# A change to a kernel

A Trainium2 kernel in raw Bass. Each change is traced through the code before it is run; then its result is given, and at the end why.

## The inputs

From the reference program:

~~~python
kernel_name = 'mk_seq_preln_d1_jaxref_r8_a2981b'
_drawn_inputs = setup_inputs
def setup_inputs(seed: int=0):
    np.random.seed(seed)
    _w = jnp.asarray
    def _L0_attn_setup():
        import jax, jax.numpy as jnp
        import numpy as np
        D_K, D_MODEL, NUM_HEADS = (64, 128, 16)
        def _xavier(key, shape):
            fan_in, fan_out = (shape[-2], shape[-1])
            limit = float(np.sqrt(6.0 / (fan_in + fan_out)))
            return jax.random.uniform(key, shape, jnp.float32, -limit, limit)
        key = jax.random.key(seed)
        kx, kq, kk, kv, ko = jax.random.split(key, 5)
        x = jax.random.normal(kx, (2, 256, D_MODEL), dtype=jnp.float32)
        w_q = _xavier(kq, (NUM_HEADS, D_MODEL, D_K))
        w_k = _xavier(kk, (NUM_HEADS, D_MODEL, D_K))
        w_v = _xavier(kv, (NUM_HEADS, D_MODEL, D_K))
        w_o = _xavier(ko, (NUM_HEADS * D_K, D_MODEL))
        return {'x': x, 'w_q': w_q, 'w_k': w_k, 'w_v': w_v, 'w_o': w_o}
    _L0_attn_in = _L0_attn_setup()
    def _L0_ffn_setup():
        import math
        import jax, jax.numpy as jnp
        import numpy as np
        B, S, D, F, E = (8, 256, 128, 512, 8)
        CAPACITY_FACTOR = 1.0
        key = jax.random.key(seed)
        k1, k2, k3, k4 = jax.random.split(key, 4)
        x = jax.random.normal(k1, (B, S, D), dtype=jnp.float32)
        Wr = jax.random.normal(k2, (D, E), dtype=jnp.float32) * (1.0 / math.sqrt(D))
        W1 = jax.random.normal(k3, (E, D, F), dtype=jnp.float32) * (1.0 / math.sqrt(D))
        W2 = jax.random.normal(k4, (E, F, D), dtype=jnp.float32) * (1.0 / math.sqrt(F))
        return {'x': x, 'Wr': Wr, 'W1': W1, 'W2': W2}
    _L0_ffn_in = _L0_ffn_setup()
    _d = {'L0_attn_x': _L0_attn_in['x'], 'L0_attn_w_q': _L0_attn_in['w_q'], 'L0_attn_w_k': _L0_attn_in['w_k'], 'L0_attn_w_v': _L0_attn_in['w_v'], 'L0_attn_w_o': _L0_attn_in['w_o'], 'L0_ffn_Wr': _L0_ffn_in['Wr'], 'L0_ffn_W1': _L0_ffn_in['W1'], 'L0_ffn_W2': _L0_ffn_in['W2']}
    _x0 = _d['L0_attn_x']
    _d['L0_attn_x'] = jax.random.normal(jax.random.fold_in(jax.random.key(seed), 1), (4, 1024, 128), dtype=_x0.dtype)
    del _x0
    return _d
def setup_inputs(seed=0):
    import zlib
    import numpy as np
    out = dict(_drawn_inputs(seed))
    spreads = {}
    factors = {}
    for name, (base, spread) in spreads.items():
        noise = np.random.default_rng([zlib.crc32(name.encode()), seed]).standard_normal(out[name].shape)
        drawn = base * np.exp(spread * noise) if base else spread * noise
        out[name] = jnp.asarray(drawn.astype(out[name].dtype))
    for name, factor in factors.items():
        out[name] = (out[name] * factor).astype(out[name].dtype)
    return out
~~~

## The kernel

This version passes the check below. Parts that the changes do not touch are left out, as marked.

~~~python
from contextlib import ExitStack
import concourse.bass as bass
from concourse import mybir
F32 = mybir.dt.float32
F32R = mybir.dt.float32r
I32 = mybir.dt.int32
U32 = mybir.dt.uint32
BF16 = mybir.dt.bfloat16
ALU = mybir.AluOpType
ACT = mybir.ActivationFunctionType
AX_X = mybir.AxisListType.X
P = 128
HALF = 512
EPS = 1e-5
OCTS = 4
def block_kernel(nc, x_in, w_q, w_k, w_v, w_o, w_r, w_1, w_2, out):
    B, S, D = x_in.shape
    H, _, DK = w_q.shape
    E, _, F = w_1.shape
# ... lines 20 to 22 left out
    KT = S // P
    HT = HALF // P
# ... lines 25 to 29 left out
    ST = CAP // P
    SCALE = 1.0 / float(DK) ** 0.5
    KC = DK + 1
# ... lines 33 to 40 left out
    W = D + 2
    slots_d = nc.dram_tensor("tokens_by_slot", (E * CAP, W), F32, kind="Internal").ap()
    out_rows = out.rearrange("b s d -> (b s) d")
    with ExitStack() as ctx:
        def sb(name, shape, dt=F32):
            return ctx.enter_context(nc.sbuf_tensor(name, shape, dt))
        def sem(name):
            return ctx.enter_context(nc.semaphore(name))
        x2 = sb("x2", [P, TT * W])[:, :].rearrange("p (t w) -> p t w", w=W)
        ring = sb("ring", [P, KT * S])
# ... lines 51 to 68 left out
        with ExitStack() as later:
            def sb_later(name, shape, dt=F32):
                return later.enter_context(nc.sbuf_tensor(name, shape, dt))
# ... lines 72 to 78 left out
        keysA = [[sb(f"keysA{i}{p}", [P, S], F32R) for p in range(2)] for i in range(2)]
        queriesA = [[sb(f"queriesA{i}{p}", [P, S], F32R) for p in range(2)] for i in range(2)]
        keysB = [[sb(f"keysB{i}{p}", [KC, S], F32R) for p in range(2)] for i in range(2)]
        queriesB = [[sb(f"queriesB{i}{p}", [KC, S], F32R) for p in range(2)] for i in range(2)]
        hT = sb("hT", [P, T])
        h2T = hT[:, 0:S]
        wst = [sb(f"wst{i}", [P, 6 * DK]) for i in range(2)]
        wo = [sb(f"wo{i}", [P, D]) for i in range(3)]
        h_high, h_low = (sb(n, [P, S], F32R) for n in ("h_high", "h_low"))
        w_high, w_low = ([sb(f"{n}{i}", [P, 4 * DK], F32R) for i in range(2)] for n in ("w_high", "w_low"))
        qk_high, qk_rest = ([sb(f"{n}{i}", [P, HALF], F32R) for i in range(2)] for n in ("qk_high", "qk_rest"))
        V = [sb(f"V{i}", [P, KT * P]) for i in range(2)]
        acc = [sb(f"acc{i}", [P, S]) for i in range(2)]
# ... lines 92 to 94 left out
        mxw = [sb(f"mxw{i}", [P, 2 * HT]) for i in range(2)]
        mxt = [sb(f"mxt{i}", [2 * HT, P], F32R) for i in range(2)]
        ones = sb("ones", [P, DK])
        XE = min(E, KT * S // (ST * W))
        def xe(e):
            at = (e % XE) * ST * W
            return ring[:, at:at + ST * W].rearrange("p (n w) -> p n w", w=W)
        def P_tile(kt, p):
            at = (2 * kt + p) * HALF
            return ring[:, at:at + HALF]
        def P_both(kt):
            return ring[:, kt * S:(kt + 1) * S]
        ps_w = ctx.enter_context(nc.psum_tensor("ps_w", [P, 2 * S], F32))
# ... lines 108 to 119 stand in the diff
        first_placed = [sem(f"first_placed{g}") for g in range(2)]
        x_loaded = [sem(f"x_loaded{b}") for b in range(B)]
        w_loaded = [sem(f"w_loaded{i}") for i in range(2)]
        wo_loaded = [sem(f"wo_loaded{i}") for i in range(3)]
# ... lines 124 to 138 left out
        qk_done = sem("qk_done")
# ... lines 140 to 146 left out
        m_done = [sem(f"m_done{p}") for p in range(2)]
        maxed = sem("maxed")
        c_turned = sem("c_turned")
        c_copied = sem("c_copied")
# ... lines 151 to 207 left out
        def turn_bank(b, g):
            return ps_s[g] if b == 0 else lent_turn
        def sums_bank(j, h):
            return lent_qk if (j, h) == (LAST, 0) else ps_s[2]
        end_heads = [[[lent_max, lent_turn]] * 2, [[lent_max, lent_turn], ps_s[0:2]]]
        end_sums = [lent_qk, ps_z]
        end_turns = [lent_qk, lent_max]
        centre_bank = [ps_s[0], ps_s[1], ps_s[2], ps_z]
# ... lines 216 to 225 stand in the diff
        CLEAR_FROM, CLEARED = 3, 2 * P
        LAST = PAIRS - 1
        def joint(j):
            return j < LAST - 1
# ... lines 230 to 250 left out
        def part_of(u):
            b, t0, nt = ROUTED[u]
            return slice(b * QT + t0, b * QT + t0 + nt)
# ... lines 254 to 262 left out
        def _(sp):
# ... lines 264 to 268 left out
            def load_weights(j, par):
                hp = j % HP
                view = wst[par][:, 0:4 * DK].rearrange("p (h t k) -> p h t k", h=2, t=2)
                if j == 0:
                    view = wst[par][:, 0:4 * DK].rearrange("p (t h k) -> p h t k", h=2, t=2)
                sp.dma_start(view[:, :, 0, :], wq_d[:, 2 * hp:2 * hp + 2, :]).then_inc(w_loaded[par], 16)
                sp.dma_start(view[:, :, 1, :], wk_d[:, 2 * hp:2 * hp + 2, :]).then_inc(w_loaded[par], 16)
                sp.dma_start(wst[par][:, 4 * DK:6 * DK].rearrange("p (h k) -> p h k", h=2),
# ... lines 277 to 282 left out
            load_weights(1, 1)
            load_wo(0)
            load_wo(1)
            load_tokens(2)
# ... lines 287 to 311 stand in the diff
                sp.dma_start(queriesB[0][1][0:DK, c].bitcast(F32),
                             first_rest_q[DK:P, c].bitcast(F32)).then_inc(first_placed[1], 16)
            def place(j, par, use):
                half, p = divmod(use, 2)
                c = slice(half * HALF, (half + 1) * HALF)
                s = use % 2
                upper_rows, lower_rows = slice(0, DK), slice(DK, P)
                hi, lo = (upper_rows, lower_rows) if p == 0 else (lower_rows, upper_rows)
                q, k = qk_high[s][0:DK, :].bitcast(F32), qk_high[s][DK:P, :].bitcast(F32)
                sp.wait_ge(qk_cast, 4 * (j - 1) + use + 1)
                if use < 3:
                    sp.dma_start(keysA[par][p][hi, c].bitcast(F32), k).then_inc(high_placed[s], 16)
                sp.dma_start(queriesA[par][p][hi, c].bitcast(F32), q).then_inc(high_placed[s], 16)
                sp.dma_start(queriesA[par][p][lo, c].bitcast(F32), q).then_inc(high_placed[s], 16)
                sp.dma_start(keysB[par][p][0:DK, c].bitcast(F32), k).then_inc(high_placed[s], 16)
                sp.wait_ge(qk_low, 4 * (j - 1) + use + 1)
                sp.dma_start(keysA[par][p][lo, c].bitcast(F32),
                             qk_rest[s][DK:P, :].bitcast(F32)).then_inc(low_placed[s], 16)
                sp.dma_start(queriesB[par][p][0:DK, c].bitcast(F32),
                             qk_rest[s][0:DK, :].bitcast(F32)).then_inc(low_placed[s], 16)
            def place_max(j, par, h):
                sp.wait_ge(c_copied, 2 * j + h + 1)
                for p in range(2):
                    sp.dma_start(queriesB[par][p][DK:KC, h * HALF:(h + 1) * HALF].bitcast(F32)
                                 .rearrange("o (t q) -> o t q", q=P),
                                 mxt[h][p * HT:(p + 1) * HT, :].bitcast(F32)).then_inc(c_placed, 16)
            def spread_sums(j):
                sp.wait_ge(recip_done, 4 * sums_no(j, 1))
                for h in range(2):
                    if j > 0:
                        sp.wait_ge(z_ready, 2 * (j - 1) + h + 1)
                    for p in range(2):
                        made = sums[p * DK + h * DK // 2:p * DK + (h + 1) * DK // 2, :]
                        for k in range(2):
                            sp.dma_start(by_sums[h][p * DK + k * DK // 2:p * DK + (k + 1) * DK // 2, :], made
                                         ).then_inc(spread[h], 16)
            def pair(j, par, b):
# ... lines 349 to 357 stand in the diff
                    load_weights(j + 2, par)
                if not last:
                    if not known(j, 0):
                        sp.wait_ge(scores_ready, 2 * UNITS * j)
                    for use in range(2 if known(j, 0) else 0, 4):
                        place(j + 1, nxt, use)
                if known(j, 0):
                    load_tokens(3)
                place_max(j, par, 1)
# ... lines 367 to 371 left out
                if not last:
                    place_max(j + 1, nxt, 0)
# ... lines 374 to 400 left out
        def _(pool):
# ... lines 402 to 409 left out
            for n in range(4):
                if n > 0:
                    pool.wait_ge(keys_filled, n)
                pool.memset(keysB[n // 2][n % 2][DK:KC, :].bitcast(F32), -1.0).then_inc(keys_filled, 1)
# ... lines 414 to 430 left out
                then(pool.tensor_tensor(y, y, t, ALU.mult))
                then(pool.tensor_tensor(t, moments[:, n, :, 0], y, ALU.mult))
                pool.tensor_scalar(t, t, -1.0, 0.0, ALU.mult, ALU.add).then_inc(root_ready, 1)
# ... lines 434 to 446 stand in the diff
                          channel_multiplier=1).then_inc(row_numbers, 1)
            def scatter(u, tiles):
                b, t0, nt = ROUTED[u]
# ... lines 450 to 458 left out
            def split_low_weights(j, par):
                pool.wait_ge(w_high_split, j - 1)
                pool.tensor_tensor(w_low[par][:, :], wst[par][:, 0:4 * DK], w_high[par][:, :].bitcast(F32),
                                   ALU.subtract).then_inc(w_low_split, 1)
            def split_low_tokens(b, g):
                pool.wait_ge(high_split, 2 * b + g + 1)
                c, at = slice(g * HALF, (g + 1) * HALF), b * S + g * HALF
                pool.tensor_tensor(h_low[:, c], hT[:, at:at + HALF], h_high[:, c].bitcast(F32),
                                   ALU.subtract).then_inc(low_split, 1)
# ... lines 468 to 509 left out
        def _(act):
            def copy_hT(b, g):
                n = 2 * b + g
                act.wait_ge(h_turned, n + 1)
                act.activation(hT[:, n * HALF:(n + 1) * HALF], turn_bank(b, g),
                               ACT.Copy).then_inc(hT_ready, 1)
            for g in range(2):
                copy_hT(0, g)
            def copy_h2T(b, g):
# ... lines 519 to 521 left out
                act.activation(h2T[:, g * HALF:(g + 1) * HALF], lent_turn, ACT.Copy).then_inc(h2T_ready, 1)
# ... lines 523 to 526 left out
            def normalise(n, b, g, tile, done):
# ... lines 528 to 531 left out
                ins.then_inc(done, 1)
# ... lines 533 to 537 left out
            def end_copy(h, k):
                at = (2 * h + k) * 2 * P
                act.wait_ge(end_turned, 2 * h + k + 1)
                act.activation(h2T[:, at:at + 2 * P], end_turns[k][:, 0:2 * P], ACT.Copy).then_inc(end_copied, 1)
            def copy_wr():
                act.wait_ge(wr_made, 1)
                act.activation(wr_c[:, :], lent_turn[:, 0:E], ACT.Copy).then_inc(wr_ready, 1)
            def clear_slots(n):
                act.wait_ge(blank_ready, 2)
# ... lines 547 to 556 stand in the diff
                if not (known(j, 1) and use < 2):
                    act.wait_ge(high_placed[s], (112 if s else 128) * (j - 1) + 64 * (use // 2))
                    act.wait_ge(qk_low, 4 * (j - 1) + use - 1)
                act.wait_ge(qk_done, 4 * j + use + 1)
                if use == 3:
                    act.activation(keysA[par][1][DK:P, HALF:S], bank[DK:P, :], ACT.Copy).then_inc(key_direct, 1)
                act.activation(qk_high[s][:, :], bank, ACT.Copy).then_inc(qk_cast, 1)
            def split_high_weights(j, par):
                act.wait_ge(w_loaded[par], 48 * (j // 2) + 48)
                act.activation(w_high[par][:, :], wst[par][:, 0:4 * DK], ACT.Copy).then_inc(w_high_split, 1)
            def split_high_tokens(b, g):
                act.wait_ge(hT_ready, 2 * b + g + 1)
                if b > 0:
                    act.wait_ge(qk_done, 4 * HP * b - 2 + 2 * g)
                c, at = slice(g * HALF, (g + 1) * HALF), b * S + g * HALF
                act.activation(h_high[:, c], hT[:, at:at + HALF], ACT.Copy).then_inc(high_split, 1)
            def copy_v(j, par, half, bank):
                act.wait_ge(v_done, 2 * j + half + 1)
                act.activation(V[par][:, half * HALF:(half + 1) * HALF], bank,
                               ACT.Copy).then_inc(v_copied, 1)
            def copy_max(j, h, bank):
                act.wait_ge(c_turned, 2 * j + h + 1)
                act.activation(mxt[h][:, :], bank[0:2 * HT, 0:P], ACT.Copy).then_inc(c_copied, 1)
            def copy_z(j, h):
# ... lines 581 to 583 left out
                act.activation(z[j % 2][h][:, :], ps_z[:, :], ACT.Copy).then_inc(z_copied, 1)
            def copy_sums_out(j, h):
# ... lines 586 to 588 left out
                elif (j, h) in ((LAST - 1, 1), (LAST, 0)):
                    act.wait_ge(z_ready, 2 * j + h)
                elif j > 0:
                    for g in range(2):
                        act.wait_ge(spread[g], 64 * j)
                act.activation(sums[:, :], sums_bank(j, h), ACT.Copy).then_inc(sums_copied, 1)
            def unit(j, oct, k):
# ... lines 596 to 601 left out
                act.activation(P_tile(kt, p), ps_s[k % 3][:, :], ACT.Exp, scale=SCALE).then_inc(exp_done, 1)
            def pair(j, par, b):
                nxt = 1 - par
                last = known(j, LAST)
                for oct in range(OCTS):
# ... lines 607 to 618 left out
                    elif oct < 2 and not last:
                        cast_qk(j + 1, nxt, 2 + oct)
# ... lines 621 to 624 left out
                    if oct in (0, 2) and not last:
                        copy_v(j + 1, nxt, oct // 2, lent_out)
                    if known(j, 0) and oct == 0:
                        cast_qk(1, 1, 2)
                    if oct == 1:
                        copy_max(j, 1, lent_max)
                    if oct == 3 and not last:
                        copy_max(j + 1, 0, lent_max)
# ... lines 633 to 644 left out
                    if early(j, 0) is not None and oct < 2:
                        first_norm(early(j, 0), oct)
                    if CLEAR_FROM <= j < CLEAR_FROM + E * CAP // CLEARED // OCTS:
                        clear_slots(OCTS * (j - CLEAR_FROM) + oct)
# ... lines 649 to 664 stand in the diff
            end_copy(0, 1)
            copy_z(LAST, 1)
            shares(B - 1)
            copy_sums_out(LAST, 1)
# ... lines 669 to 671 left out
            for e in range(E):
                act.wait_ge(w1_centred, e + 1)
                act.activation(w1_high[:, e * F:(e + 1) * F], centre_bank[e % 4], ACT.Copy).then_inc(w1_split, 1)
            def high_tokens(e):
# ... lines 676 to 678 left out
                act.activation(xeT_high[e % 2][:, :], ps_t[e % 2], ACT.Copy).then_inc(xeT_split, 1)
            ps_t = [lent_qk, lent_turn]
            high_tokens(0)
            for e in range(E):
                if e >= 2:
                    act.wait_ge(down_done, ST * (e - 1))
                for c in range(1, FC, 2):
                    act.wait_ge(up_done, e * FC + c + 1)
                    act.activation(rT[e % 2][:, c * HALF:(c + 1) * HALF], ps_s[1][:, :],
# ... lines 688 to 691 left out
        def _(dve):
# ... lines 693 to 724 left out
            def first_norm(g):
                for t in range(g * HT, (g + 1) * HT):
                    ins = dve.tensor_scalar(h_tok(0)[:, t, :], x_tile(0, t), moments[:, 0, t, 0:1],
                                            roots[:, 0, 1, t:t + 1], ALU.subtract, ALU.mult)
# ... lines 729 to 731 left out
            inverse_root(0, slice(0, QT))
# ... lines 733 to 742 left out
            def choose(u, bank):
# ... lines 744 to 748 left out
                then(dve.tensor_reduce(top, made, AX_X, ALU.max))
                dve.tensor_tensor(ex[:, t, :], made, wide(top, nt), ALU.subtract)
# ... lines 751 to 753 left out
                then(dve.tensor_reduce(first_e, marked, AX_X, ALU.min))
                dve.tensor_tensor(hot_of(u).rearrange("p (t e) -> p t e", e=E), marked, wide(first_e, nt),
                                  ALU.is_equal).then_inc(onehot_ready, 1)
            def add_totals(u):
                dve.wait_ge(onehot_ready, u + 1)
                with nc.allow_low_precision(reason="counts of at most eight tiles are exact"):
                    dve.tensor_reduce(totals[:, u, :], hot_of(u).rearrange("p (t e) -> p e t", e=E), AX_X,
                                      ALU.add).then_inc(totals_ready, 1)
            def find_slots(u, bank):
# ... lines 763 to 768 left out
                then(dve.tensor_reduce(rank, kept, AX_X, ALU.add))
# ... lines 770 to 774 left out
            def find_shares(u):
# ... lines 776 to 778 left out
                then(dve.tensor_reduce(total, ex[:, part_of(u), :], AX_X, ALU.add))
# ... lines 780 to 783 left out
            def low_qk(j, use):
                s = use % 2
                if not (j == 1 and use < 2):
                    dve.wait_ge(low_placed[s], 32 * (2 * (j - 1) + use // 2))
# ... lines 788 to 801 stand in the diff
                dve.reciprocal(sums[:, c], sums[:, c]).then_inc(recip_done, 1)
            def scale_z(j, h):
                if joint(j):
# ... lines 805 to 810 left out
            def add_out(j, h, bank):
                b = j // HP
                dve.wait_ge(wo_done, out_no(j, h))
                at = x_tiles(b, h * HT, HT)
                dve.tensor_tensor(at, bank.rearrange("p (t d) -> p t d", d=D), at, ALU.add).then_inc(wo_added, 1)
            def end_half(h):
# ... lines 817 to 821 left out
                for k in range(2):
                    tiles = range(h * HT + 2 * k, h * HT + 2 * k + 2)
                    dve.wait_ge(end_out, HT if h == 0 else tiles[-1] + 1)
                    for t in tiles:
                        c = slice((t - h * HT) * P, (t - h * HT + 1) * P)
# ... lines 827 to 830 left out
                    for t in tiles:
                        c = slice((t - h * HT) * P, (t - h * HT + 1) * P)
# ... lines 833 to 842 left out
            def end_root(h):
                n, c = 2 * B - 1, slice(h * HT, (h + 1) * HT)
# ... lines 845 to 849 left out
            def end_root_done(h):
                n, c = 2 * B - 1, slice(h * HT, (h + 1) * HT)
# ... lines 852 to 859 left out
            def pair(j, par, b):
                nxt = 1 - par
                first, last = known(j, 0), known(j, LAST)
                for oct in range(OCTS):
                    v = 8 * j + 6 + 2 * oct
                    h, qt = (1, 2) if oct == 0 else (0, 2 * oct - 2) if oct < 3 else (1, 0)
                    if not (last and oct >= 2):
                        vh, vqt = ((1, 1), (1, 3), (0, 1), (0, 3))[oct]
                        reduce_max(v - 1, vh, vqt, 1)
                        reduce_max(v - 1, vh, vqt, 0)
# ... lines 870 to 873 left out
                    if oct == 3 and known(j, LAST - 1):
                        recip(j, 0, 0)
                    if last and oct == 3:
# ... lines 877 to 883 stand in the diff
                        low_qk(j + 2, oct - 2)
                    if outputs(j, oct) is not None:
                        add_out(*outputs(j, oct), lent_out)
# ... lines 887 to 890 left out
                    if routed(j, "c") is not None and oct == 2:
                        choose(routed(j, "c"), lent_turn)
                        shift(routed(j, "c"))
                    if routed(j, "d") is not None and oct == 0:
                        find_slots(routed(j, "d"), lent_turn)
                    if not (last and oct >= 1):
                        if oct in (1, 3) and not (first and oct == 1):
                            dve.wait_ge(c_turned, 2 * j + (1 if oct == 1 else 2))
                        reduce_max(v, h, qt, 1)
                        reduce_max(v, h, qt, 0)
# ... lines 901 to 915 left out
                        add_totals(routed(j, "c"))
                    if routed(j, "d") is not None and oct == 0:
                        find_shares(routed(j, "d"))
# ... lines 919 to 931 stand in the diff
            choose(B - 1, lent_out)
            shift(B - 1)
            add_totals(B - 1)
# ... lines 935 to 943 left out
            ps_t = [lent_qk, lent_turn]
# ... lines 945 to 952 left out
            def low_tokens(e):
                dve.wait_ge(xeT_split, e + 1)
                dve.tensor_tensor(xeT_low[e % 2][:, :], ps_t[e % 2], xeT_high[e % 2][:, :].bitcast(F32),
                                  ALU.subtract).then_inc(xeT_ready, 1)
            for e in range(E):
                piece = slice(e * F, (e + 1) * F)
                dve.wait_ge(w1_split, e + 1)
                dve.tensor_tensor(w1_low[:, piece], centre_bank[e % 4], w1_high[:, piece].bitcast(F32),
                                  ALU.subtract).then_inc(w1_ready, 1)
            low_tokens(0)
            for e in range(E):
                if e >= 2:
                    dve.wait_ge(down_done, ST * (e - 1))
                for c in range(0, FC, 2):
                    dve.wait_ge(up_done, e * FC + c + 1)
                    dve.tensor_scalar(rT[e % 2][:, c * HALF:(c + 1) * HALF], ps_s[0][:, :], 0.0, None,
# ... lines 969 to 974 left out
        def _(pe):
            pe.wait_ge(consts, 3)
            pe.wait_ge(dve_consts, 4)
            def spin(times, bank=ps_z):
                for _ in range(times):
                    pe.matmul(bank[:, 0:P], ident[:, :], ident[:, :], start=True, stop=True)
            def turn_h(b, g):
                pe.wait_ge(h_ready, 2 * b + g + 1)
                for i in range(HT):
                    mm = pe.transpose(turn_bank(b, g)[:, i * P:(i + 1) * P], h_tok(b)[:, HT * g + i, :], ident[:, :])
                mm.then_inc(h_turned, 1)
            def project_qk(j, par, use, b):
                half, p = divmod(use, 2)
                w, c = slice(p * P, (p + 1) * P), slice(half * HALF, (half + 1) * HALF)
                bank = qk_bank(j, use)
                if known(j, 1):
                    pe.wait_ge(w_loaded[par], 48)
                    mm = pe.matmul(bank, wst[par][:, w], hT[:, c], start=True, stop=True)
                else:
# ... lines 994 to 997 left out
                    mm = pe.matmul(bank, w_high[par][:, w], h_high[:, c], start=False, stop=True)
                mm.then_inc(qk_done, 1)
            def project_v(j, par, half, b, bank):
                pe.wait_ge(w_loaded[par], 48 * (j // 2) + 48)
                for i in range(HT):
                    t = b * S + half * HALF + i * P
                    mm = pe.matmul(bank[:, i * P:(i + 1) * P], hT[:, t:t + P],
                                   wst[par][:, 4 * DK:6 * DK], start=True, stop=True)
                mm.then_inc(v_done, 1)
# ... lines 1007 to 1025 stand in the diff
                pe.wait_ge(key_direct, j)
            def later_highs_placed(j):
                pe.wait_ge(high_placed[1], 112 * j)
# ... lines 1029 to 1035 stand in the diff
                    for s in range(2):
                        pe.wait_ge(low_placed[s], 64 * j)
            def turn_max(j, h, bank):
                pe.wait_ge(maxed, 8 * (2 * j + h) + 8)
                pe.transpose(bank[0:2 * HT, 0:P], mxw[h][:, :], ident[:, :]).then_inc(c_turned, 1)
            def scores(j, par, oct, k):
# ... lines 1042 to 1044 left out
                if k == 0 and oct == 2 and j == 0:
                    pe.wait_ge(first_placed[1], 16 * 3)
# ... lines 1047 to 1053 left out
                c = slice(h * HALF, (h + 1) * HALF)
                t = slice(kt * P, (kt + 1) * P)
                pe.matmul(ps_s[k % 3][:, :], keysA[par][p][:, t], queriesA[par][p][:, c], start=True, stop=False)
                pe.matmul(ps_s[k % 3][:, :], keysB[par][p][:, t], queriesB[par][p][:, c], start=False,
                          stop=True).then_inc(scores_ready, 1)
            def values(j, par, oct):
# ... lines 1060 to 1067 stand in the diff
                    kt = 4 * (oct % 2) + i
                    pe.wait_ge(exp_done, 2 * UNITS * j + 8 * oct + 2 * i + 2)
                    for p in range(2):
                        mm = pe.matmul(ps_z[p * DK:(p + 1) * DK, :],
                                       V[par][:, kt * P + p * DK:kt * P + (p + 1) * DK], P_tile(kt, p),
                                       start=(kt == 0), stop=(kt == KT - 1))
                mm.then_inc(pv_done, 1)
            def sums_by_pe(j, h, tiles):
                for kt in tiles:
                    for p in range(2):
                        pe.matmul(sums_bank(j, h)[p * DK:(p + 1) * DK, :], ones[:, :], P_tile(kt, p),
                                  start=(kt == KT - LAST_BY_PE), stop=False)
            def softmax_sums(j, h, by_pe=0):
                bank = sums_bank(j, h)
                pe.wait_ge(summed, 7 * (2 * j + h) + 7 - by_pe)
                if joint(j):
                    for p in range(2):
                        for half in range(2):
                            at = p * DK + half * DK // 2
                            mm = pe.matmul(bank[at:at + DK // 2, :], ones[:, 0:DK // 2],
                                           acc[half][:, p * HALF:(p + 1) * HALF], start=True, stop=True)
                    mm.then_inc(sums_done, 1)
                    return
                for p in range(2):
                    mm = pe.matmul(bank[p * DK:(p + 1) * DK, :], ones[:, :], acc[h][:, p * HALF:(p + 1) * HALF],
                                   start=(by_pe == 0), stop=True)
                mm.then_inc(sums_done, 1)
            def project_out(j, h, bank):
# ... lines 1096 to 1099 left out
                for i in range(HT):
                    mm = pe.matmul(bank[:, i * P:(i + 1) * P], z[j % 2][h][:, i * P:(i + 1) * P], wo[j % 3][:, :],
                                   start=True, stop=True)
                mm.then_inc(wo_done, 1)
            def turn_h2(b, g):
                pe.wait_ge(wo_added, 2 * HP * (b + 1))
                pe.wait_ge(residual_ready, b + 1)
                for i in range(HT):
                    mm = pe.transpose(lent_turn[:, i * P:(i + 1) * P], x_tile(b, HT * g + i), ident[:, :])
                mm.then_inc(h2_turned, 1)
            def make_logits(u, bank, tiles):
# ... lines 1111 to 1118 left out
                for t in tiles:
                    mm = pe.matmul(bank[:, t * E:(t + 1) * E], h2T[:, (t0 + t) * P:(t0 + t + 1) * P], wr_c[:, :],
                                   start=True, stop=True)
                if tiles[-1] == nt - 1:
                    mm.then_inc(logits_done, 1)
            def end_turn_sums(h):
# ... lines 1125 to 1127 left out
                for i in range(HT):
                    mm = pe.transpose(end_sums[h][:, i * P:(i + 1) * P], sums[:, i * P:(i + 1) * P], ident[:, :])
                mm.then_inc(sums_turned, 1)
            def end_project(h, tiles):
                pe.wait_ge(wo_loaded[LAST % 3], 16 * (LAST // 3) + 16)
                pe.wait_ge(z_copied, 2 * LAST + h + 1)
                for i in tiles:
                    for p in range(2):
                        r = slice(p * DK, (p + 1) * DK)
                        mm = pe.matmul(end_heads[h][i // 2][p][:, i * P:(i + 1) * P], z[LAST % 2][h][r, i * P:(i + 1) * P], wo[LAST % 3][r, :],
                                       start=True, stop=True)
                    mm.then_inc(end_out, 1)
            def end_turn(h, k):
# ... lines 1141 to 1143 left out
                for i in range(2):
                    mm = pe.transpose(end_turns[k][:, i * P:(i + 1) * P],
                                      x_tile(B - 1, h * HT + 2 * k + i), ident[:, :])
                mm.then_inc(end_turned, 1)
            def count_ranks(u, bank):
# ... lines 1149 to 1154 left out
                for t in range(nt - 1):
                    one = hot_of(u)[:, t * E:(t + 1) * E].rearrange("p (o e) -> p o e", o=1)
                    mm = pe.matmul(made[:, t + 1:nt, :], ones_b[:, :], one.to_broadcast([P, nt - 1 - t, E]),
                                   start=False, stop=(u == 0 and t == nt - 2), skip_group_check=True)
                for w in range(u):
                    mm = pe.matmul(made, ones_b[:, :], totals[:, w:w + 1, :].to_broadcast([P, nt, E]),
                                   start=False, stop=(w == u - 1), skip_group_check=True)
                mm.then_inc(ranks_done, 1)
            def pair(j, par, b):
                nxt = 1 - par
                first, last = known(j, 0), known(j, LAST)
                next_b, second_b = (j + 1) // HP, (j + 2) // HP
                for oct in range(OCTS):
# ... lines 1168 to 1176 left out
                    if not last and oct < 2:
                        pe.wait_ge(maxed, all_out - 1)
                        project_qk(j + 1, nxt, 1 if first and oct == 0 else 2 + oct, next_b)
                    if oct >= 2 and not known(j, LAST - 1, LAST):
                        pe.wait_ge(maxed, all_out - 1)
# ... lines 1182 to 1185 left out
                    if c is not None and oct == 2:
                        pe.wait_ge(maxed, all_out - 1)
# ... lines 1188 to 1190 left out
                    if not (last and oct >= 2):
                        pe.wait_ge(maxed, all_out)
                    if not last and oct in (0, 2):
                        project_v(j + 1, nxt, oct // 2, next_b, lent_out)
# ... lines 1195 to 1202 left out
                    if known(j, B) and oct == 0:
                        pe.wait_ge(wr_loaded, 16)
                        pe.wait_ge(centre_ready, 1)
                        pe.matmul(lent_turn[:, 0:E], centre[:, :], wr[:, :], start=True, stop=True).then_inc(wr_made, 1)
                    if c is not None and oct == 2:
                        make_logits(c, lent_turn, range(HT, QT))
                    if routed(j, "d") is not None and oct == 0:
                        count_ranks(routed(j, "d"), lent_turn)
                    if oct == 1:
                        turn_max(j, 1, lent_max)
                    if not last and oct == 3:
                        turn_max(j + 1, 0, lent_max)
# ... lines 1215 to 1218 left out
                    if visits:
# ... lines 1220 to 1237 left out
                        if oct in (1, 3):
                            pe.wait_ge(c_copied, 2 * j + 2 + oct // 2)
# ... lines 1240 to 1243 left out
                    def visit(v, second):
                        if oct == 0:
                            max_scores(v, par, 1, 2 + second)
                        elif oct < 3:
                            max_scores(v, nxt, 0, 2 * oct - 2 + second)
                        else:
                            max_scores(v, nxt, 1, second)
# ... lines 1251 to 1260 left out
                    if visits:
                        visit(v + 1, 1)
            spin(16)
            for g in range(2):
# ... lines 1265 to 1291 stand in the diff
            make_logits(B - 1, lent_out, range(HT))
            sums_by_pe(LAST, 1, range(KT - LAST_BY_PE, KT))
            count_ranks(B - 1, lent_out)
            softmax_sums(LAST, 1, LAST_BY_PE)
# ... lines 1296 to 1312 left out
            ps_t = [lent_qk, lent_turn]
            def turn_tokens(e):
# ... lines 1315 to 1317 left out
                for i in range(ST):
                    mm = pe.transpose(ps_t[e % 2][:, i * P:(i + 1) * P], xe(e)[:, i, 0:D], ident[:, :])
                mm.then_inc(xe_turned, 1)
            def down(e):
                for st in range(ST):
# ... lines 1323 to 1325 left out
                    for c in range(FC):
                        if st == 0:
                            pe.wait_ge(relu_done[c % 2], FC // 2 * e + c // 2 + 1)
                        mm = pe.matmul(down_bank(st),
                                       rT[e % 2][:, c * HALF + st * P:c * HALF + (st + 1) * P],
                                       w2_sb[:, (c * E + e) * D:(c * E + e + 1) * D], start=(c == 0), stop=(c == FC - 1))
                    mm.then_inc(down_done, 1)
# ... lines 1333 to 1335 left out
            for e in range(E):
                pe.wait_ge(xeT_ready, e + 1)
                for c in range(FC):
# ... lines 1339 to 1341 left out
                    w = slice(e * F + c * P, e * F + (c + 1) * P)
                    pe.matmul(ps_s[n % 2][:, :], w1_low[:, w], xeT_high[e % 2][:, :], start=True, stop=False)
                    pe.matmul(ps_s[n % 2][:, :], w1_high[:, w], xeT_low[e % 2][:, :], start=False, stop=False)
                    pe.matmul(ps_s[n % 2][:, :], w1_high[:, w], xeT_high[e % 2][:, :], start=False,
# ... lines 1346 to 1366 left out
~~~

## The check

Each version is built for the chip and then run in the instruction-level simulator with its race detector on. The run must end, and the outputs must be finite and agree with the reference within bounds. A version can fail by a data race, a semaphore race, a deadlock, NaN or inf, wrong values, a read of memory that it has not written, or a refusal by the build. The simulator fills memory that was never written with NaN and refuses most reads of bytes that still belong to an earlier tile.

## Change 1, to the kernel above

~~~diff
--- before.py
+++ after.py
@@ -108,12 +108,12 @@
         ps_m = [ctx.enter_context(nc.psum_tensor(f"ps_m{i}", [P, S], F32)) for i in range(2)]
         ps_s = [ps_w[:, i * HALF:(i + 1) * HALF] for i in range(3)]
         ps_z = ps_w[:, 3 * HALF:4 * HALF]
-        ps_v = [[m[:, :] for m in ps_m], [ps_w[:, 0:S], ps_w[:, S:2 * S]]]
         lent_qk, lent_turn = ps_m[1][:, 0:HALF], ps_m[1][:, HALF:S]
         lent_out, lent_max = ps_m[0][:, 0:HALF], ps_m[0][:, HALF:S]
         x_first = sem("x_first")
         keys_filled = sem("keys_filled")
         first_cast = sem("first_cast")
+        first_cast_by_dve = sem("first_cast_by_dve")
         first_copied = sem("first_copied")
         first_key_low = sem("first_key_low")
         first_low = sem("first_low")
@@ -216,10 +216,10 @@
         def down_bank(st):
             return [ps_z, lent_out][st % 2][:, 0:P]
         def qk_bank(j, use):
-            return {(1, 0): ps_s[1], (1, 2): lent_turn}.get((j, use), lent_qk)
-        first_k = [ps_m[0][:, g * HALF:(g + 1) * HALF] for g in range(2)]
-        first_q = [ps_m[1][:, 0:HALF], ps_z]
-        first_keys = ring[:, 0:S]
+            return {(1, 0): ps_s[2], (1, 2): lent_turn}.get((j, use), lent_qk)
+        first_k = [ps_s[g] for g in range(2)]
+        first_q = [ps_s[2], ps_z]
+        first_keys, first_queries = (ring[:, k * S:(k + 1) * S] for k in range(2))
         first_rest_k, first_rest_q = (a[:, :].bitcast(F32R) for a in acc)
         block = ctx.enter_context(nc.Block())
         LAST_BY_PE = 2
@@ -287,25 +287,25 @@
             load_wo(2)
             def place_first():
                 own = [slice(0, DK), slice(DK, P)]
-                sp.wait_ge(first_cast, 4)
+                sp.wait_ge(first_cast, 3)
+                sp.wait_ge(first_cast_by_dve, 3)
                 for p in range(2):
                     sp.dma_start(keysB[0][p][0:DK, :].bitcast(F32),
                                  keysA[0][p][own[p], :].bitcast(F32)).then_inc(first_placed[0], 16)
                 for g in range(2):
                     c = slice(g * HALF, (g + 1) * HALF)
-                    sp.wait_ge(first_cast, 6 + 2 * g)
+                    sp.wait_ge(first_cast, (3, 5)[g])
                     for p in range(2):
                         sp.dma_start(queriesA[0][p][own[1 - p], c].bitcast(F32),
                                      queriesA[0][p][own[p], c].bitcast(F32)).then_inc(first_placed[g], 16)
-                    if g == 0:
-                        sp.wait_ge(first_low, 2)
-                        sp.dma_start(queriesB[0][1][0:DK, c].bitcast(F32),
-                                     first_rest_q[own[1], c].bitcast(F32)).then_inc(first_placed[g], 16)
-                        sp.wait_ge(first_key_low, 4)
-                        for p in range(2):
-                            sp.dma_start(keysA[0][p][own[1 - p], :].bitcast(F32),
-                                         first_rest_k[own[p], :].bitcast(F32)).then_inc(first_placed[0], 16)
-                        place_max(0, 0, 0)
+                sp.wait_ge(first_key_low, 4)
+                for p in range(2):
+                    sp.dma_start(keysA[0][p][own[1 - p], :].bitcast(F32),
+                                 first_rest_k[own[p], :].bitcast(F32)).then_inc(first_placed[0], 16)
+                sp.wait_ge(first_low, 2)
+                sp.dma_start(queriesB[0][1][0:DK, 0:HALF].bitcast(F32),
+                             first_rest_q[own[1], 0:HALF].bitcast(F32)).then_inc(first_placed[0], 16)
+                place_max(0, 0, 0)
             def place_first_rest():
                 c = slice(HALF, S)
                 sp.wait_ge(first_low, 4)
@@ -349,9 +349,9 @@
                 nxt = 1 - par
                 last = known(j, LAST)
                 if known(j, 0):
-                    for use in range(2):
-                        place(1, nxt, use)
+                    place(1, nxt, 0)
                     place_first_rest()
+                    place(1, nxt, 1)
                     sp.dma_start(wr[:, :], w_r).then_inc(wr_loaded, 16)
                 if not known(j, LAST - 1, LAST):
                     sp.wait_ge(v_done, 2 * j + 2)
@@ -434,13 +434,19 @@
             def residual(b):
                 pool.wait_ge(h_ready, 2 * b + 2)
                 pool.tensor_tensor(x_tiles(b), x_tiles(b), h_tok(b), ALU.add).then_inc(residual_ready, 1)
+            def first_remainders(copied, to, copies, high, c, done, count):
+                pool.wait_ge(first_copied, copied)
+                for p, r in enumerate((slice(0, DK), slice(DK, P))):
+                    pool.tensor_tensor(to[p][r, c], copies[r, c], high[0][p][r, c].bitcast(F32),
+                                       ALU.subtract).then_inc(done, 1)
+                    pool.wait_ge(done, count + p + 1)
+            halves = [slice(g * HALF, (g + 1) * HALF) for g in range(2)]
+            pool.wait_ge(first_cast_by_dve, 3)
             for g in range(2):
-                pool.wait_ge(first_copied, g + 1)
-                c = slice(g * HALF, (g + 1) * HALF)
-                for p, r in enumerate((slice(0, DK), slice(DK, P))):
-                    pool.tensor_tensor(first_rest_k[r, c], first_keys[r, c], keysA[0][p][r, c].bitcast(F32),
-                                       ALU.subtract).then_inc(first_key_low, 1)
-                    pool.wait_ge(first_key_low, 2 * g + p + 1)
+                first_remainders(g + 1, [first_rest_k] * 2, first_keys, keysA, halves[g], first_key_low, 2 * g)
+            for g in range(2):
+                first_remainders(g + 3, [queriesB[0][0], first_rest_q], first_queries, queriesA, halves[g],
+                                 first_low, 2 * g)
             residual(0)
             def number_rows():
                 pool.iota(x2[:, :, W - 1].bitcast(I32), pattern=[[P, TT]], base=0,
@@ -547,10 +553,13 @@
                 act.dma_start(slots_d[n * CLEARED:(n + 1) * CLEARED, :].rearrange("(p n) w -> p n w", p=P),
                               blank[:, :].rearrange("p (o w) -> p o w", o=1).to_broadcast([P, CLEARED // P, W])
                               ).then_inc(slots_cleared, 16)
-            def cast_first(done, bank, to, c):
+            def cast_first(done, bank, to, c, heads):
                 act.wait_ge(qk_done, done)
-                for p, r in enumerate((slice(0, DK), slice(DK, P))):
+                for p in heads:
+                    r = slice(p * DK, (p + 1) * DK)
                     act.activation(to[0][p][r, c], bank[r, :], ACT.Copy).then_inc(first_cast, 1)
+            def copy_first(to, bank):
+                act.activation(to, bank, ACT.Copy).then_inc(first_copied, 1)
             def cast_qk(j, par, use):
                 s = use % 2
                 bank = qk_bank(j, use)
@@ -649,16 +658,18 @@
                     if routed(j, "c") is not None and oct == 3:
                         shares(routed(j, "c"))
             first_half, second_half = slice(0, HALF), slice(HALF, S)
-            cast_first(1, first_k[0], keysA, first_half)
-            cast_first(2, first_k[1], keysA, second_half)
-            cast_first(3, first_q[0], queriesA, first_half)
-            for g in range(2):
-                act.activation(first_keys[:, g * HALF:(g + 1) * HALF], first_k[g], ACT.Copy).then_inc(first_copied, 1)
-            cast_first(4, first_q[1], queriesA, second_half)
-            copy_max(0, 0, ps_s[0])
-            copy_v(0, 0, 0, ps_s[2])
+            cast_first(1, first_q[0], queriesA, first_half, [0])
+            cast_first(2, first_k[0], keysA, first_half, [0])
+            cast_first(3, first_k[1], keysA, second_half, [0])
+            copy_first(first_keys[:, first_half], first_k[0])
+            copy_first(first_keys[:, second_half], first_k[1])
+            copy_first(first_queries[:, first_half], first_q[0])
+            cast_first(4, first_q[1], queriesA, second_half, range(2))
+            copy_first(first_queries[:, second_half], first_q[1])
+            copy_v(0, 0, 0, ps_s[0])
+            copy_v(0, 0, 1, ps_s[1])
             cast_qk(1, 1, 0)
-            copy_v(0, 0, 1, ps_s[0])
+            copy_max(0, 0, ps_z)
             in_order(act, pair)
             act.wait_ge(logits_done, B - 1)
             end_copy(0, 0)
@@ -788,14 +799,12 @@
                 dve.wait_ge(qk_cast, 4 * (j - 1) + use + 1)
                 dve.tensor_tensor(qk_rest[s][:, :], qk_bank(j, use), qk_high[s][:, :].bitcast(F32),
                                   ALU.subtract).then_inc(qk_low, 1)
-            def low_first(cast, bank, high, rest, c):
-                for p, r in enumerate((slice(0, DK), slice(DK, P))):
-                    dve.wait_ge(first_cast, cast + p + 1)
-                    dve.tensor_tensor(rest[p][r, c], bank[r, :], high[0][p][r, c].bitcast(F32),
-                                      ALU.subtract).then_inc(first_low, 1)
-            def reduce_max(v, h, qt, p, banks=0):
+            def cast_first(done, bank, to, c):
+                dve.wait_ge(qk_done, done)
+                dve.tensor_copy(to[0][1][DK:P, c], bank[DK:P, :]).then_inc(first_cast_by_dve, 1)
+            def reduce_max(v, h, qt, p):
                 dve.wait_ge(m_done[p], v + 1)
-                dve.tensor_reduce(mxw[h][:, p * HT + qt:p * HT + qt + 1], ps_v[banks][p], AX_X, ALU.max).then_inc(maxed, 1)
+                dve.tensor_reduce(mxw[h][:, p * HT + qt:p * HT + qt + 1], ps_m[p][:, :], AX_X, ALU.max).then_inc(maxed, 1)
             def recip(j, h, quarter):
                 c = slice(quarter * P, (quarter + 1) * P)
                 dve.wait_ge(sums_copied, sums_no(j, h))
@@ -877,7 +886,6 @@
                         end_half(0)
                     if first and oct == 0:
                         low_qk(1, 1)
-                        low_first(6, first_q[1], queriesA, [queriesB[0][0], first_rest_q], slice(HALF, S))
                     if oct < 2 and not last:
                         low_qk(j + 1, 2 + oct)
                     if oct >= 2 and not known(j, LAST - 1, LAST):
@@ -919,13 +927,14 @@
                     if known(j, 2) and oct == 1:
                         dve.tensor_scalar(centre[:, :], ident[:, :], -1.0 / D, None, ALU.add).then_inc(centre_ready, 1)
             first_half, second_half = slice(0, HALF), slice(HALF, S)
-            low_first(4, first_q[0], queriesA, [queriesB[0][0], first_rest_q], first_half)
-            for v in range(4):
+            cast_first(1, first_q[0], queriesA, first_half)
+            cast_first(2, first_k[0], keysA, first_half)
+            cast_first(3, first_k[1], keysA, second_half)
+            for v in range(5):
+                if v == 4:
+                    low_qk(1, 0)
                 for p in (1, 0):
-                    reduce_max(v, 0, v, p, 1 - v % 2)
-            for p in (1, 0):
-                reduce_max(4, 1, 0, p)
-            low_qk(1, 0)
+                    reduce_max(v, v // HT, v % HT, p)
             in_order(dve, pair)
             end_root(0)
             end_root_done(0)
@@ -1007,19 +1016,24 @@
             def project_first(w, c, bank):
                 pe.wait_ge(w_loaded[0], 48)
                 pe.matmul(bank, wst[0][:, w], hT[:, c], start=True, stop=True).then_inc(qk_done, 1)
-            def max_scores(v, par, h, qt, banks=0):
+            def max_scores(v, par, h, qt):
                 at = h * HALF + qt * P
-                if v >= 4:
-                    pe.wait_ge(maxed, 2 * v)
-                elif v >= 2:
-                    pe.wait_ge(maxed, 2 * (v - 1))
+                pe.wait_ge(maxed, 2 * v)
                 for kh in range(2):
                     for p in (1, 0):
                         r = slice(p * DK, (p + 1) * DK)
-                        mm = pe.matmul(ps_v[banks][p][:, kh * HALF:(kh + 1) * HALF], queriesA[par][p][r, at:at + P],
+                        mm = pe.matmul(ps_m[p][:, kh * HALF:(kh + 1) * HALF], queriesA[par][p][r, at:at + P],
                                        keysA[par][p][r, kh * HALF:(kh + 1) * HALF], start=True, stop=True)
                         if kh == 1:
                             mm.then_inc(m_done[p], 1)
+            def first_visit(v, p):
+                at, r = v * P, slice(p * DK, (p + 1) * DK)
+                if v > 0:
+                    pe.wait_ge(maxed, 2 * v - p)
+                for kh in range(2):
+                    mm = pe.matmul(ps_m[p][:, kh * HALF:(kh + 1) * HALF], queriesA[0][p][r, at:at + P],
+                                   keysA[0][p][r, kh * HALF:(kh + 1) * HALF], start=True, stop=True)
+                mm.then_inc(m_done[p], 1)
             def highs_placed(j):
                 pe.wait_ge(high_placed[0], 128 * j)
                 pe.wait_ge(high_placed[1], 112 * j - 48)
@@ -1029,7 +1043,7 @@
             def operands_placed(j):
                 if j == 0:
                     pe.wait_ge(first_placed[0], 16 * 7)
-                    pe.wait_ge(first_low, 2)
+                    pe.wait_ge(first_low, 4)
                     pe.wait_ge(qk_low, 1)
                     pe.wait_ge(keys_filled, 4)
                 else:
@@ -1060,8 +1074,6 @@
                 h = oct // 2
                 if oct == 0:
                     pe.wait_ge(v_copied, 2 * j + 2)
-                if oct == 0 and j == 0:
-                    pe.wait_ge(first_low, 4)
                 if oct % 2 == 0 and not (known(j, 0) and oct == 0):
                     pe.wait_ge(z_copied, 2 * j + h)
                 for i in range(4):
@@ -1265,27 +1277,34 @@
                 turn_h(0, g)
             first_half, second_half = slice(0, HALF), slice(HALF, S)
             pe.wait_ge(hT_ready, 1)
+            project_first(slice(0, P), first_half, first_q[0])
             project_first(slice(P, 2 * P), first_half, first_k[0])
             pe.wait_ge(hT_ready, 2)
             project_first(slice(P, 2 * P), second_half, first_k[1])
-            project_first(slice(0, P), first_half, first_q[0])
-            pe.wait_ge(first_cast, 6)
-            max_scores(0, 0, 0, 0, 1)
-            pe.wait_ge(first_low, 2)
+            project_first(slice(0, P), second_half, first_q[1])
+            pe.wait_ge(first_cast_by_dve, 3)
+            first_visit(0, 1)
+            pe.wait_ge(first_cast, 3)
+            first_visit(0, 0)
+            first_visit(1, 1)
+            first_visit(1, 0)
+            pe.wait_ge(first_copied, 1)
+            project_v(0, 0, 0, 0, ps_s[0])
+            first_visit(2, 1)
+            first_visit(2, 0)
             pe.wait_ge(first_copied, 2)
-            max_scores(1, 0, 0, 1)
-            for v in range(2, 4):
-                max_scores(v, 0, 0, v, 1 - v % 2)
-            pe.wait_ge(maxed, 6)
-            project_first(slice(0, P), second_half, first_q[1])
-            project_v(0, 0, 0, 0, ps_s[2])
-            turn_max(0, 0, ps_s[0])
-            pe.wait_ge(first_cast, 8)
-            max_scores(4, 0, 1, 0)
+            project_v(0, 0, 1, 0, ps_s[1])
+            first_visit(3, 1)
+            first_visit(3, 0)
+            pe.wait_ge(first_copied, 3)
             project_qk(1, 1, 0, 0)
-            pe.wait_ge(c_copied, 1)
-            project_v(0, 0, 1, 0, ps_s[0])
-            max_scores(5, 0, 1, 1)
+            pe.wait_ge(first_cast, 5)
+            first_visit(4, 1)
+            first_visit(4, 0)
+            pe.wait_ge(first_copied, 4)
+            turn_max(0, 0, ps_z)
+            first_visit(5, 1)
+            first_visit(5, 0)
             pe.wait_ge(v_copied, 2)
             in_order(pe, pair)
             pe.wait_ge(wo_added, 2 * LAST)
~~~

### Trace

1. The hunks, in order.
 - PSUM names: `ps_v` goes; semaphore `first_cast_by_dve` is new.
 - Banks: `qk_bank(1, 0)` becomes `ps_s[2]`, `first_k` becomes `ps_s[0..1]`, `first_q` becomes `ps_s[2]`, `ps_z`; `first_queries` is `ring[:, S:2S]`.
 - SP: `place_first` has new waits and order; `place(1, nxt, 1)` comes after `place_first_rest`.
 - Pool: `first_remainders` makes all remainders, keys and queries.
 - ACT: `cast_first` takes heads, `copy_first` is new, the start is reordered.
 - DVE: `low_first` goes, `cast_first` is new, the maxima loop covers five visits.
 - PE: `max_scores` always waits, `first_visit` is new, `operands_placed(0)` wants `first_low >= 4`, the start is reordered.

2. Projections on PE. `qk_done` 1 is q0 in `ps_s[2]`, 2 is k0 in `ps_s[0]`, 3 is k1 in `ps_s[1]`, 4 is q1 in `ps_z`. The `spin` matmuls write `ps_z` earlier on PE, so order is PE's own. `turn_bank(0, g)` is `ps_s[g]`: k0 overwrites the turned tokens in `ps_s[0]`, which ACT copies for `hT_ready` 1, waited on. k1 follows `hT_ready >= 2`. q0 writes `ps_s[2]`, not a turn bank. All four are covered.

3. Can ACT and DVE collide on one bank? ACT reads q0 rows 0:64, DVE reads q0 rows 64:128: different quadrants, which the Trainium skill's PSUM page allows. But `copy_first(first_keys[:, first_half], first_k[0])` reads all 128 rows of `ps_s[0]`, and DVE `cast_first(2, first_k[0], ...)` reads rows 64:128 of it. ACT waits only for `qk_done`: 1, 2, 3. ACT's order is q0, k0, k1, copy k0, copy k1, copy q0; DVE's is q0, k0, k1. Nothing in ACT's `copy_first` waits for `first_cast_by_dve`. The skill states that any two engines reading the same bank and quadrant at once collide, reads against reads included.

4. Does an existing wait shut this? ACT reaches copy k0 after its own cast of k1, which waited `qk_done >= 3`. DVE's cast of k0 waits for `qk_done >= 2`; its completion is signalled only on `first_cast_by_dve`, read by SP, Pool and PE. ACT's printed start has no such wait, so the two reads of `ps_s[0]` rows 64:128 are unordered. The old code had the analogous ACT/DVE case ordered: `low_first` waited `first_cast`, `low_first(4, first_q[0])` against `cast_first(4, first_q[1])` used different banks, and `first_copied` read `first_k`, which DVE did not read. So passing code gives no instance of an unordered pair there.

5. Whether the check flags two reads is a separate question. Its race definition names "a PSUM bank conflict among them", but whether that detector reports an unordered read pair, or only accesses overlapping in simulated time, is not shown. By time: after k1 lands, ACT does cast k1 (512 columns), then copy k0. DVE after k1 lands does cast k1 of `ps_s[1]`, having cast k0 earlier if the gap was enough. k1 additionally waits for `hT_ready >= 2`. DVE costs about (120+512)/0.96 = 658 ns per cast, ACT (172+512)/1.2 = 570 ns. ACT copy k0 starts after three ACT casts, about 1710 ns from q0; DVE's k0 cast ends at about 1316 ns. Copy k1 starts at about 2280 ns; DVE's k1 cast ends at about 1974 ns. Copy q0 comes later still. With ready inputs there is no overlap in time, though nothing enforces it.

6. Does PE free banks safely? `project_v(0,0,0,...)` rewrites `ps_s[0]` after `first_copied >= 1`, and DVE's read is covered by `first_cast_by_dve >= 3`. `ps_s[1]` needs `first_copied >= 2`; `project_qk(1,1,0)` in `ps_s[2]` needs 3. `turn_max` in `ps_z` needs `first_copied >= 4`; ACT's q1 casts precede that copy. These close.

7. Visits. DVE reduces p=1 then p=0 per visit, giving `maxed` 2v+1, 2v+2. `first_visit(v,1)` waits `2v-1`: p=1 of v-1 is reduced. `first_visit(v,0)` waits `2v`. Both exact. Queries: v 0..3 use columns 0:512, head 1 from DVE cast 1, head 0 from `first_cast >= 1`, keys at 3. Visits 4, 5 use 512:768 after `first_cast >= 5`, both heads. DVE loop visits 0..4; the pair begins with `v - 1` = 5 at octave 0, column (1,1). `v // HT, v % HT` gives (1,0) for 4. `turn_max(0,0)` waits `maxed >= 8`.
 Order for deadlock: DVE at v=4 runs `low_qk(1,0)`, waiting `qk_cast >= 1`; ACT's `cast_qk(1,1,0)` follows `copy_v` twice, and PE issues `project_v` and `project_qk` beforehand. `cast_qk(1,1,0)` needs `qk_done` 5: `act.wait_ge(qk_done, 4 * j + use + 1)` = 5. Correct. `copy_max` needs `c_turned` 1, after visit 4, whose PE wait is `maxed >= 7, 8`. No cycle.

8. Pool reads SBUF only. Keys: `first_copied` 1, 2 and `keysA` from ACT. At `first_copied >= 1` ACT has signalled all head-0 casts in queue order before it, and `first_cast_by_dve >= 3` covers head 1. Queries: `first_copied >= 3` and 4; q1 casts precede copy 4 on ACT. ACT completes strictly FIFO per the skill. `queriesB[0][0]` and `first_rest_q` go through `to[p][r, c]`, rows matching; `queries` remainder in `first_rest_q` for head 1 is placed by SP. `first_low` total 4, `first_key_low` 4. `first_rest_k` is `acc[0]`, `first_rest_q` is `acc[1]`: overwritten later by the sums, in lines left out; `operands_placed(0)` requires `first_placed[0] >= 112` and `first_low` 4, and `first_placed[1]` is waited at octave 2.

9. `first_placed[0]` counts: keysB 2, queries g=0 2, keysA lows 2, queriesB 1: 7. `first_placed[1]`: 2 + 1 = 3. Matches `16 * 7` and `16 * 3`. The hazard for `first_queries` is `ring[:, S:2S]`, that is `P_both(1)`: ACT exps write it after `scores_ready`, whose PE gate is `first_low >= 4`, so Pool's reads are finished. `first_keys` is gated through `first_placed[0]`.
 First scores bank `ps_s[0]` follows `v_copied >= 2`; `ps_s[2]` follows `qk_low >= 1` in `operands_placed`; `ps_z` values: `copy_max` precedes ACT's first exp, which `values` waits on.

10. SP order: `place_max(0,0,0)` waits `c_copied` 1; earlier waits rest on ACT, DVE and Pool. `place(1, nxt, 0)` waits `qk_cast` 1, `qk_low` 1; `place_first_rest` waits `first_low` 4, all without the pair. `place(1, nxt, 1)` waits `qk_cast` 2, later produced. ACT's cast for use 1 lies in left-out lines; `operands_placed` does not rely on SP beyond 7. The delayed `place(1,1)` does not block anything the first scores need; `first_placed[1]` arrives earlier than before.

11. Weighing. Every write-read pair on the printed lines closes, and counts agree. The remaining exposure is the unordered ACT/DVE read pair in the banks of `first_k` and `first_q[0]`, rows 64:128, which nominal timing separates by roughly 300 to 400 ns for `first_k` and by more for `first_q[0]`. If the checker counts unordered reads, a bank conflict is first; if it counts conflicts only in simulated time or only with a write, the run is expected to end with correct values. The riskiest write, `project_v` into `ps_s[0]`, is closed by `pe.wait_ge(first_copied, 1)` together with `pe.wait_ge(first_cast_by_dve, 3)`. The forecast leans to a pass.

Verdict before the run: it passes the check (chance of passing: 62 in 100).

### Result

The version failed with a data race.

~~~text
PsumBankConflict: PSUM bank conflict (core 0): Activation READ(ps_w) and the earlier DVE READ(ps_w) both use PSUM bank 0, partitions 64-95, and nothing orders them: the earlier instruction is DVE instruction #43 and engine Activation is only synchronized with DVE instructions through #39.
Prior Instruction I-7861 : DVE TensorCopy wait:S[qk_done]>=2 out=[dt.float32r@keysA01_set+65536:[[1024, 64], [1, 512]]] in=[dt.float32@ps_w_set+131072:[[2048, 64], [1, 512]]]  update:S[first_cast_by_dve]++1
Current Instruction I-3738 : ACT Activation out=[dt.float32@ring_set:[[8192, 128], [1, 512]]] in=[dt.float32@ps_w_set:[[2048, 128], [1, 512]], 0, 1, 0] func=ActivationFunctionType.Copy  update:S[first_copied]++1
~~~

## Trying a fix

Steps 3 and 4 found it: DVE #43 is `cast_first(2, first_k[0], ...)`, ACT I-3738 is the first `copy_first`, and no ACT wait covers #43. `first_cast_by_dve >= 3` before the copies also orders the same slip at `first_k[1]` and `first_q[0]`.

~~~diff
--- before.py
+++ after.py
@@ -662,4 +662,5 @@
             cast_first(2, first_k[0], keysA, first_half, [0])
             cast_first(3, first_k[1], keysA, second_half, [0])
+            act.wait_ge(first_cast_by_dve, 3)
             copy_first(first_keys[:, first_half], first_k[0])
             copy_first(first_keys[:, second_half], first_k[1])
~~~

The three DVE casts finish before any full-height `copy_first` on ACT, so banks 0, 1 and 2 have no unordered read pair in one quadrant at the start. DVE waits only for `qk_done` 1 to 3, which PE issues without these copies, so no cycle arises. Count 3 is the semaphore's total. The remaining risk is a second fault hidden behind this one, in the reordered placements or the left-out pair lines; a pass is more likely. Chance of passing: 82 in 100.

The patched version passed the check.

The run confirms that the patched version passes; it was not run on a chip. The wait cures the fault: ACT's full-height `copy_first` copies now follow DVE's casts. It gives up an overlap, since the copy of `first_k[0]` needs only count 2, yet also waits for the cast of `first_k[1]`. That the pairs at `first_k[1]` and `first_q[0]` would be reported was not run separately.

## Why change 1 failed

The rule that decides the case comes from the Trainium skill's PSUM page and the message: two engines in one bank and quadrant must be ordered, reads included. ACT's `qk_done` waits order it behind PE, not behind DVE's casts. Before the change, DVE's `low_first` read only `first_q` banks after `first_cast`, and `first_copied` copies read only `first_k` banks.

On a chip, overlapping reads raise an error and mostly return wrong data. Whether these overlap in time is not run.

The trace in hindsight. Steps 3 and 4 found the exact pair and wrote that the two reads were "unordered". Step 5 went wrong: "By time: after k1 lands" replaced ordering with estimated durations. It left open whether the detector counts only accesses overlapping in simulated time, and then took all inputs to be ready together.

Step 5 also quotes a race definition with the words "a PSUM bank conflict among them"; the check as printed has no such words: it lists a data race among the failures and does not define it. What the trace did have was the rule in step 3, that reads against reads collide; the message then shows that the detector reports a pair that nothing orders. A gap of 394 ns or 306 ns is not an order.

Step 11 then set a certain finding against a doubtful reading of the check and forecast a pass. Its opening claim that every write-read pair closes is beside the point, since the fault is a read-read pair. The counts of `maxed`, `first_placed` and `first_low` in steps 7, 8 and 9 hold, and the patched version's pass agrees with them.

To carry over. When a cast is split between ACT and DVE and a later copy by one engine reads a bank and quadrant that the other's cast reads, look for a wait that orders the copy behind that cast. Reads count, and estimated timing does not supply the order.
